# A change to a kernel

A Trainium2 kernel in raw Bass. Each change is traced through the code before it is run; then its result is given, and at the end why.

## The inputs

From the reference program:

~~~python
kernel_name = 'mk_seq_preln_d1_jaxref_r4_d07f15'
_drawn_inputs = setup_inputs
def setup_inputs(seed: int=0):
    np.random.seed(seed)
    _w = jnp.asarray
    def _L0_attn_setup():
        import jax, jax.numpy as jnp
        import numpy as np
        D_MODEL = 256
        NUM_HEADS = 16
        D_HEAD = 64
        N_CTX = 512
        BATCH = 2
        SEQ = 512
        NEG = 10000000000.0
        key = jax.random.key(seed)
        kx, kk, kq, kv, ko = jax.random.split(key, 5)
        s = 1.0 / np.sqrt(D_MODEL)
        x = jax.random.normal(kx, (BATCH, SEQ, D_MODEL), dtype=jnp.float32)
        W_K = jax.random.normal(kk, (NUM_HEADS, D_HEAD, D_MODEL), dtype=jnp.float32) * s
        W_Q = jax.random.normal(kq, (NUM_HEADS, D_HEAD, D_MODEL), dtype=jnp.float32) * s
        W_V = jax.random.normal(kv, (NUM_HEADS, D_HEAD, D_MODEL), dtype=jnp.float32) * s
        W_O = jax.random.normal(ko, (D_MODEL, D_HEAD * NUM_HEADS), dtype=jnp.float32) * s
        return {'x': x, 'W_K': W_K, 'W_Q': W_Q, 'W_V': W_V, 'W_O': W_O}
    _L0_attn_in = _L0_attn_setup()
    def _L0_ffn_setup():
        import jax, jax.numpy as jnp
        import numpy as np
        NUM_EXPERTS = 8
        TOP_K = 2
        D_MODEL = 256
        EXPERT_CAP = 128
        B, S = (4, 512)
        key = jax.random.key(seed)
        ks = jax.random.split(key, 4)
        scale = 1.0 / np.sqrt(D_MODEL)
        x = jax.random.normal(ks[0], (B, S, D_MODEL), dtype=jnp.float32)
        gate_w = jax.random.normal(ks[1], (D_MODEL, NUM_EXPERTS), dtype=jnp.float32) * scale
        w1 = jax.random.normal(ks[2], (NUM_EXPERTS, D_MODEL, EXPERT_CAP), dtype=jnp.float32) * scale
        b1 = jnp.zeros((NUM_EXPERTS, EXPERT_CAP), dtype=jnp.float32)
        w2 = jax.random.normal(ks[3], (NUM_EXPERTS, EXPERT_CAP, D_MODEL), dtype=jnp.float32) * (1.0 / np.sqrt(EXPERT_CAP))
        b2 = jnp.zeros((NUM_EXPERTS, D_MODEL), dtype=jnp.float32)
        return {'x': x, 'gate_w': gate_w, 'w1': w1, 'b1': b1, 'w2': w2, 'b2': b2}
    _L0_ffn_in = _L0_ffn_setup()
    _d = {'L0_attn_x': _L0_attn_in['x'], 'L0_attn_W_K': _L0_attn_in['W_K'], 'L0_attn_W_Q': _L0_attn_in['W_Q'], 'L0_attn_W_V': _L0_attn_in['W_V'], 'L0_attn_W_O': _L0_attn_in['W_O'], 'L0_ffn_gate_w': _L0_ffn_in['gate_w'], 'L0_ffn_w1': _L0_ffn_in['w1'], 'L0_ffn_b1': _L0_ffn_in['b1'], 'L0_ffn_w2': _L0_ffn_in['w2'], 'L0_ffn_b2': _L0_ffn_in['b2']}
    _x0 = _d['L0_attn_x']
    _d['L0_attn_x'] = jax.random.normal(jax.random.fold_in(jax.random.key(seed), 1), (8, 512, 256), dtype=_x0.dtype)
    del _x0
    return _d
def setup_inputs(seed=0):
    import zlib
    import numpy as np
    out = dict(_drawn_inputs(seed))
    spreads = {'L0_ffn_b1': (0.0, 0.1), 'L0_ffn_b2': (0.0, 0.1)}
    factors = {}
    for name, (base, spread) in spreads.items():
        noise = np.random.default_rng([zlib.crc32(name.encode()), seed]).standard_normal(out[name].shape)
        drawn = base * np.exp(spread * noise) if base else spread * noise
        out[name] = jnp.asarray(drawn.astype(out[name].dtype))
    for name, factor in factors.items():
        out[name] = (out[name] * factor).astype(out[name].dtype)
    return out
~~~

## The kernel

This version passes the check below. Parts that the changes do not touch are left out, as marked.

~~~python
from contextlib import ExitStack
import concourse.bass as bass
from concourse import mybir
ALU = mybir.AluOpType
ACT = mybir.ActivationFunctionType
AX = mybir.AxisListType
F32 = mybir.dt.float32
F32R = mybir.dt.float32r
P = 128
BANK = 512
NEG = 10000000000.0
EPS = 1e-5
EULER = 2.718281828459045
FLT_MAX = 3.4028234e38
def span(start, size):
    return bass.ds(start, size)
def wait(eng, sem, b, per_batch, k):
    if isinstance(b, int):
        if b * per_batch + k > 0:
            eng.wait_ge(sem, b * per_batch + k)
    else:
        eng.wait_ge(sem, b * per_batch + k)
def wait_alone(eng, sem, b, per_batch, k, passed):
    wait(eng, sem, b, per_batch, k)
    if not isinstance(b, int):
        eng.sem_inc(passed, 1)
def build_layer(nc, x, wq_t, wk_t, wv_t, wo_t, gate_w, w1, b1_t, w2, b2, out):
    NB, SEQ, D = x.shape
    F = wq_t.shape[1]
    NE, _, CAP = w1.shape
    DH = 64
    NH = F // DH
    NPAIR = NH // 2
    NT = SEQ // P
    NC = D // P
    NG = F // P
    HALF = NPAIR // 2
    SCALE = DH ** -0.5
    SW = P * NT * (NT + 1) // 2
    WSZ = NC * F
    assert SEQ == BANK and CAP == P and NC * F == NG * D == NE * NC * CAP == NE * D
    assert NT == 4 and NPAIR == 8 and NC == 2 and NB % 2 == 0 and NE == 8
    S_AT = [P * t * (t + 1) // 2 for t in range(NT)]
    PT_AT = {0: 0, 1: 512, 3: 896, 2: 1024}
    PT_UNITS = [((0,), 512), ((1, 3), 512), ((2,), 256)]
    SC_UNITS = [((3,), (0,)), ((2,), (0,)), ((1, 0), (0, 256))]
    AUX = 14
    K_V1, K_O1, K_XNT, K_V0, K_O0 = (0, 3, 4, 5), (1, 2), (6, 7), (8, 11, 12, 13), (9, 10)
    def aux_k(b, k):
        if isinstance(b, int) and b == 0 and 0 <= k < 4:
            return 6 + (k == 3)
        return 4 + k - (1 if isinstance(b, int) and b == NB - 1 and k > 8 else 0)
    aux_o1_last = AUX * (NB - 1) + aux_k(NB - 1, K_O0[1]) + 1
    aux_moe = aux_o1_last + 2
    with ExitStack() as ctx:
        def sb(name, shape, dt=F32):
            return ctx.enter_context(nc.sbuf_tensor(name, shape, dt))
        def bank(name):
            return ctx.enter_context(nc.psum_tensor(name, [P, BANK], F32))
        def sem(name):
            return ctx.enter_context(nc.semaphore(name))
# ... lines 62 to 64 left out
        xn = sb("xn", [P, NT, D])
# ... lines 66 to 93 left out
        before = sb("before", [P, NE, NE])
# ... lines 95 to 100 left out
        def w_part(i, part):
            return w_split[:, (2 * i + part) * WSZ:(2 * i + part + 1) * WSZ]
# ... lines 103 to 120 left out
        aux_bank = bank("aux_bank")
        sc_bank = [bank(f"sc_bank{i}") for i in range(3)]
        pt_bank = [bank(f"pt_bank{i}") for i in range(2)]
        z_bank = bank("z_bank")
# ... lines 125 to 142 left out
        xn_ready = sem("xn_ready")
        aux_ready, aux_free = sem("aux_ready"), sem("aux_free")
# ... lines 145 to 150 left out
        sc_masked = sem("sc_masked")
# ... lines 152 to 155 left out
        pt_copied = sem("pt_copied")
        z_ready = sem("z_ready")
        z_hi, z_lo = sem("z_hi"), sem("z_lo")
# ... lines 159 to 173 left out
        gates_hi, gates_lo = sem("gates_hi"), sem("gates_lo")
        pick_ready = sem("pick_ready")
        moe_w_hi, moe_w_lo = sem("moe_w_hi"), sem("moe_w_lo")
        res_ready = sem("res_ready")
        zero_set = sem("zero_set")
# ... lines 179 to 181 left out
        XNT_SLOTS = [(3, 1), (4, 0)]
        V0_SLOTS = [(4, 1), (6, 0), (6, 1), (7, 0)]
        O0_SLOTS = [(5, 0), (5, 1)]
        STATS_SLOT, NORM_SLOT = (0, 0), (1, 0)
        MOE_STATS_SLOT = (4, 1)
        GATES_SLOT, W1_SLOT, W2_SLOT = (3, 1), (6, 0), (7, 0)
        LOGIT_SLOT, LOGIT_BACK_SLOT, SELECT_SLOT = (4, 1), (6, 0), (7, 1)
        def after(slot):
            p, ab = slot
            return (p, 1) if ab == 0 else (p + 1, 0)
        XNT_EXPERTS = [1, 2]
        LOGITS_AT, LOGIT_BACK_AT, SELT_AT = 3, 3, 7
        GATES_AT, SELECT_AT = 5, 6
        ROUTE = 12
        ROUTE_HEAD, ROUTE_GATES, ROUTE_COMPARE, ROUTE_SELECT = 2, 5, 6, 10
        def wait_z_used(eng, b, p):
            if p >= 0:
                wait(eng, aux_ready, b, AUX, aux_k(b, (K_O1 if p < HALF else K_O0)[1]) + 1)
            elif isinstance(b, int):
                wait(eng, aux_ready, b - 1, AUX, aux_k(b - 1, K_O0[1]) + 1)
            else:
                wait(eng, aux_ready, b, AUX, aux_k(b, K_O0[1]) + 1 - AUX)
        block = ctx.enter_context(nc.Block())
        def batches(eng, body):
            with eng.Fori(1, NB - 2, 2) as i:
                body(i, 1)
                body(i + 1, 0)
        def x_tiles(b, t, n):
            return x_sb[:, span(b * (NT * D) + t * D, n * D)]
        w_raw = [buf[:, :, 0:WSZ // 2] for buf in (pt_sb[:, 0], pt_sb[:, 1], s_sb, pt_sb[:, 1])]
        start_bank = [aux_bank, z_bank]
        @block.sync
        def _(sp):
            sp.dma_start(x_tiles(0, 0, NT).rearrange("p (t d) -> p t d", t=NT),
                         x[0].rearrange("(t p) d -> p t d", p=P)).then_inc(d_x0, 16)
            weights = [w.rearrange("(c p) f -> p c f", p=P) for w in (wk_t, wq_t, wv_t)]
            for i in range(3):
                sp.dma_start(w_raw[i], weights[i]).then_inc(d_w[i], 16)
            sp.dma_start(x_tiles(1, 0, NT).rearrange("p (t d) -> p t d", t=NT),
                         x[1].rearrange("(t p) d -> p t d", p=P)).then_inc(d_x1, 16)
            sp.wait_ge(w_lo, 2)
            for c in range(2):
                sp.dma_start(w_raw[3][:, c, :].rearrange("p (g d) -> p g d", g=NG // 2),
                             wo_t[c * (F // 2):(c + 1) * (F // 2), :].rearrange("(g p) d -> p g d", p=P))\
                  .then_inc(d_w[3], 16)
            sp.dma_start(b1_sb[:, :], b1_t).then_inc(d_small, 16)
            sp.wait_ge(const_set, 7)
            sp.dma_start(gate_raw[:, :, 0:NE], gate_w.rearrange("(c p) e -> p c e", p=P)).then_inc(d_small, 16)
            def duplicate(b, per, k, buf):
                wait_alone(sp, kq_lo, b, 2 * per, 2 * k + 1, passed)
                wait(sp, d_dup, b, 32 * per, 32 * k)
                for head, (src, dst) in enumerate(((0, 64), (64, 0))):
                    sp.dma_start(k_dup[dst:dst + 64, buf, head, :, :].bitcast(F32),
                                 k_dup[src:src + 64, buf, head, :, :].bitcast(F32)).then_inc(d_dup, 16)
            def batch(b, first_pair=1, last_pair=NPAIR):
                for p in range(first_pair, last_pair + 1):
                    duplicate(b, NPAIR, p, p % 2)
            duplicate(0, 0, 0, 0)
            batch(0, last_pair=1)
            for b in range(2, NB):
                sp.dma_start(x_tiles(b, 0, NT).rearrange("p (t d) -> p t d", t=NT),
                             x[b].rearrange("(t p) d -> p t d", p=P)).then_inc(d_x, 16)
            batch(0, first_pair=2)
            batches(sp, lambda b, q: batch(b))
            batch(NB - 1, last_pair=NPAIR - 2)
            sp.wait_ge(z_ready, NPAIR * (NB - 1) + HALF)
            for a in range(NT):
                sp.dma_start(w1_raw[:, a, :].rearrange("p (e c h) -> p e c h", e=2, c=NC),
                             w1[2 * a:2 * a + 2].rearrange("e (c p) h -> p e c h", p=P)).then_inc(d_w1, 16)
            sp.wait_ge(zero_set, 1)
            for t in range(NT):
                sp.dma_start(b2_raw[32 * t:32 * t + NE, :], b2).then_inc(d_b2, 16)
            batch(NB - 1, NPAIR - 1, NPAIR - 1)
            sp.wait_ge(moe_w_lo, 1)
            for a in range(NT):
                sp.dma_start(w1_raw[:, a, :].rearrange("p (e d) -> p e d", e=2),
                             w2[2 * a:2 * a + 2].rearrange("e p d -> p e d")).then_inc(d_w2, 16)
            with sp.Fori(0, NB) as m:
                sp.wait_ge(res_ready, 2 * m + 2)
                sp.dma_start(out[span(m, 1)].rearrange("b (t p) d -> p (b t) d", p=P),
                             x_tiles(m, 0, NT).rearrange("p (t d) -> p t d", t=NT)).then_inc(d_out, 16)
            sp.wait_ge(d_out, 16 * NB)
        @block.gpsimd
        def _(pool):
            pool.memset(minus_half[:, :], -0.5).then_inc(const_set, 1)
            pool.memset(euler[:, :], EULER).then_inc(const_set, 1)
            pool.memset(ident[:, :], 0.0).then_inc(const_set, 1)
            pool.memset(mask[:, :], 0.0).then_inc(const_set, 1)
            pool.memset(before[:, :, :], 1.0).then_inc(const_set, 1)
            pool.memset(sel_pad[:, :, :], 0.0).then_inc(const_set, 1)
            pool.memset(gate_raw[:, :, :], 0.0).then_inc(const_set, 1)
            pool.wait_ge(const_set, 7)
            pool.affine_select(out=ident[:, :], in_=ident[:, :], compare_op=ALU.not_equal, fill=1.0,
                               base=0, pattern=[[-1, P]], channel_multiplier=1).then_inc(const_set, 1)
            pool.affine_select(out=mask[:, SEQ - P:SEQ], in_=mask[:, SEQ - P:SEQ], compare_op=ALU.is_ge,
                               fill=-NEG, base=0, pattern=[[-1, P]], channel_multiplier=1).then_inc(const_set, 1)
            pool.affine_select(out=before[:, :, :], in_=before[:, :, :], compare_op=ALU.is_ge, fill=0.0,
                               base=-1, pattern=[[1, NE], [-1, NE]], channel_multiplier=0).then_inc(const_set, 1)
            def rsqrt(c, k):
                wait_alone(pool, ln_step, c, 2, 2 * k + 2, passed)
                pool.tensor_scalar(var_eps[:, :], bn_mv[:, :, 1], EPS, None, ALU.add).then_inc(pool_step, 1)
                wait(pool, pool_step, c, 1, k + 1)
                pool.tensor_tensor(rstd[:, :], var_eps[:, :], minus_half[:, :], ALU.pow).then_inc(rstd_ready, 1)
            def rsqrt_moe(c, k):
                b = c + k
                wait_alone(pool, ln_moe_step, c, 2, 2 * k + 2, passed)
                pool.tensor_scalar(var_moe[:, :], mv_moe[:, :, 1], EPS, None, ALU.add)\
                    .then_inc(moe_pool_step, 1)
                wait(pool, moe_pool_step, c, 2, 2 * k + 1)
                pool.tensor_tensor(rstd_moe[:, span(b * NT, NT)], var_moe[:, :], minus_half[:, :], ALU.pow)\
                    .then_inc(moe_pool_step, 1)
                wait(pool, moe_pool_step, c, 2, 2 * k + 2)
                wait(pool, mean_moe_ready, c, 1, k + 1)
                pool.tensor_tensor(shift_moe[:, span(b * NT, NT)], mean_moe[:, :], rstd_moe[:, span(b * NT, NT)],
                                   ALU.mult).then_inc(rstd_moe_ready, 1)
            def route_exp_part(m, k):
                wait(pool, route_step, m, ROUTE, ROUTE * k + ROUTE_HEAD)
                pool.tensor_tensor(gate[:, :, :].rearrange("p t e -> p (t e)"), euler[:, :],
                                   logit[:, :, :].rearrange("p t e -> p (t e)"), ALU.pow).then_inc(route_exp, 1)
            def batch(b, q):
                rsqrt(b, 1)
                rsqrt_moe(b, -1)
            rsqrt(0, 0)
            for i in (2, 3):
                pool.wait_ge(w_hi, i + 1)
                pool.tensor_tensor(w_part(i, 1).rearrange("p (c f) -> p c f", c=2), w_raw[i],
                                   w_part(i, 0).rearrange("p (c f) -> p c f", c=2).bitcast(F32), ALU.subtract)\
                    .then_inc(vo_lo, 1)
            rsqrt(0, 1)
            batches(pool, batch)
            pool.wait_ge(aux_ready, AUX * (NB - 1) + aux_k(NB - 1, K_XNT[1]) + 1)
            pool.memset(b2_raw, 0.0).then_inc(zero_set, 1)
            rsqrt_moe(NB - 1, -1)
            route_exp_part(0, 0)
            for count, src, hi, lo in ((2, w1_raw, w_part(1, 0).rearrange("p (a n) -> p a n", a=NT),
                                        w_part(1, 1).rearrange("p (a n) -> p a n", a=NT)),
                                       (3, b2_raw, b2s[0], b2s[1])):
                pool.wait_ge(moe_w_hi, count)
                pool.tensor_tensor(lo, src, hi.bitcast(F32), ALU.subtract).then_inc(moe_w_lo, 1)
            rsqrt_moe(NB, -1)
            route_exp_part(0, 1)
            batches(pool, lambda m, q: route_exp_part(m, 1))
        @block.scalar
        def _(act):
            def weight_hi(i, src, dst, landed, count, done):
                act.wait_ge(landed, count)
                act.activation(dst, src, ACT.Copy).then_inc(done, 1)
            def attention_weight_hi(i, count=16):
                weight_hi(i, w_raw[i], w_part(i, 0).rearrange("p (c f) -> p c f", c=2), d_w[i], count, w_hi)
            def xnt_hi(b, per, k, u, buf, bank=aux_bank):
                wait(act, aux_ready, b, per, k + 1)
                act.activation(xnT[:, buf, 0, u, :], bank[:, :], ACT.Copy).then_inc(xn_hi, 1)
            def v_unit(b, k, half, t):
                wait(act, aux_ready, b, AUX, aux_k(b, k) + 1)
                v_copy(half, t, aux_bank)
            def first_v_unit(t):
                act.wait_ge(aux_ready, NC + t + 1)
                v_copy(0, t, start_bank[t % 2])
            def v_copy(half, t, bank):
                act.activation(v_sb[:, t, half * SEQ:(half + 1) * SEQ], bank[:, :], ACT.Copy)\
                   .then_inc(aux_free, 1)
            def k_hi(b, p, buf):
                wait(act, kq_ready, b, 2 * NPAIR, 2 * p + 1)
                wait(act, d_dup, b, 32 * NPAIR, 32 * (p - 1))
                for head in range(2):
                    r = slice(64 * head, 64 * head + 64)
                    last = act.activation(k_dup[r, buf, head, 0, :], kq_bank[r, :], ACT.Copy)
                last.then_inc(kq_hi, 1)
            def q_hi(b, p, buf):
                wait(act, kq_ready, b, 2 * NPAIR, 2 * p + 2)
                for head in range(2):
                    r = slice(64 * head, 64 * head + 64)
                    last = act.activation(q_stk[r, buf, head, :], kq_bank[r, :], ACT.Copy)
                last.then_inc(kq_hi, 1)
            def exps(b, h, order):
                for t in order:
                    wait(act, sc_masked, b, 4 * NH, 4 * h + NT - t)
                    s = s_sb[:, h % 2, S_AT[t]:S_AT[t] + P * (t + 1)]
                    act.activation(s, s, ACT.Exp, bias=neg_max[:, h % 2, t:t + 1], scale=-1.0,
                                   accum_out=row_sum[:, h % 2, t:t + 1]).then_inc(exp_done, 1)
            def pt_copy(b, h, unit):
                n = 3 * h + unit
                wait(act, pt_ready, b, 3 * NH, n + 1)
                tiles, width = PT_UNITS[unit]
                at = PT_AT[tiles[0]]
                pair = h // 2
                if unit == 0:
                    wait(act, z_ready, b, NPAIR, pair - 1)
                act.activation(pt_sb[:, pair % 2, h % 2, at:at + width], pt_bank[n % 2][:, 0:width], ACT.Copy)\
                   .then_inc(pt_copied, 1)
            def z_part(b, p):
                wait(act, z_ready, b, NPAIR, p + 1)
                wait_z_used(act, b, p)
                act.activation(zT[:, 0, p % HALF, :], z_bank[:, :], ACT.Copy).then_inc(z_hi, 1)
            def normalise_moe(c, k, aux, ka, tiles=range(NT)):
                wait(act, norm_step, c, 1, k + 1)
                wait(act, aux_ready, *aux, ka)
                for t in tiles:
                    last = act.activation(xn[:, t, :], x_tiles(c + k, t, 1), ACT.Identity,
# ... lines 381 to 383 left out
            def batch(b, q, first=False, last=False):
                for p in range(NPAIR):
                    for ab in range(2):
                        h = 2 * p + ab
                        slot = (p, ab)
                        if ab == 0 and not (first and p < 2):
                            z_part(b, p - 2)
                        if not (last and p == NPAIR - 1):
                            (k_hi if ab == 0 else q_hi)(b, p + 1, (p + 1) % 2)
                        for half, slots, ks in ((1, V1_SLOTS, K_V1), (0, V0_SLOTS, K_V0)):
                            for t in range(NT):
                                skip = last and half == 0
                                if slot == after(slots[t]) and not skip:
                                    v_unit(b, ks[t], half, t)
                        for u in range(NC):
                            if slot == after(XNT_SLOTS[u]):
                                xnt_hi(b, AUX, aux_k(b, K_XNT[u]), u, 1 - q)
                        if last and slot == after(LOGIT_SLOT):
                            logitT_copy(0, 0, aux_bank)
                        has_prev = not (first and h == 0)
                        if ab == 1:
                            exps(b, h, (3,))
                        if first and h == 3:
                            act.wait_ge(vo_lo, 2)
                        if has_prev:
                            pt_copy(b, h - 1, 0)
                        if ab == 0:
                            exps(b, h, (3,))
                        exps(b, h, (2,))
                        if has_prev:
                            pt_copy(b, h - 1, 1)
                        exps(b, h, (1, 0))
                        if has_prev:
                            pt_copy(b, h - 1, 2)
                        if first and h == 0:
                            for t in (2, 3):
                                first_v_unit(t)
                            attention_weight_hi(3, 32)
                        if last and slot == NORM_SLOT:
                            normalise_moe(0, 0, (b, AUX), aux_k(0, K_XNT[1]) + 1 - AUX)
                        if last:
                            prepare_experts(slot)
            def prepare_experts(slot):
                if slot == GATES_SLOT:
                    weight_hi(2, gate_raw[:, :, :], gates_w[:, 0], d_small, 32, gates_hi)
                    for t in range(NT):
                        r = slice(32 * t, 32 * t + 32)
                        last = act.activation(pick[r, :], ident[r, 32 * t:32 * t + NE], ACT.Copy)
                    last.then_inc(pick_ready, 1)
                if slot == W1_SLOT:
                    weight_hi(0, w1_raw, w_part(0, 0).rearrange("p (a n) -> p a n", a=NT), d_w1, 16 * NT, moe_w_hi)
# ... lines 435 to 437 left out
                if slot == W2_SLOT:
                    weight_hi(1, w1_raw, w_part(1, 0).rearrange("p (a n) -> p a n", a=NT), d_w2, 16 * NT, moe_w_hi)
                    weight_hi(2, b2_raw, b2s[0], d_b2, 16 * NT, moe_w_hi)
            def logitT_copy(m, k, bank):
                wait(act, route_ready, m, 3, 3 * k + 1)
                act.activation(logitT, bank[0:32, :], ACT.Copy).then_inc(logitT_ready, 1)
            attention_weight_hi(0)
            for u in range(NC):
                xnt_hi(0, 0, u, u, 0, start_bank[u])
            attention_weight_hi(1)
            attention_weight_hi(2)
            k_hi(0, 0, 0)
            q_hi(0, 0, 0)
            for t in range(2):
                first_v_unit(t)
            batch(0, 0, first=True)
            batches(act, lambda b, q: batch(b, q))
            batch(NB - 1, 1, last=True)
            z_part(NB, -2)
            for unit in range(3):
                pt_copy(NB, -1, unit)
            z_part(NB, -1)
            def selT_copy(m, k, q):
                wait(act, route_ready, m, 3, 3 * k + 3)
                for t in range(NT):
                    act.activation(selT[q][32 * t:32 * t + 32, t * P:(t + 1) * P],
                                   route_bank[32 * t:32 * t + 32, 0:P], ACT.Copy).then_inc(selT_ready, 1)
            def experts(m, q, last=False):
                for e in range(NE):
                    wait(act, up_ready, m, NE, e + 1)
                    wait(act, h_sel_ready, m, NE, e - 1)
                    act.activation(h_sb[e % 2], up_bank[e % 2][:, :], ACT.Gelu, bias=b1_sb[:, e:e + 1])\
                       .then_inc(h_ready, 1)
                    if not last and e == 0:
                        normalise_moe(m, 1, (m, 2), aux_moe, (0, 1))
                    wait(act, h_sel_ready, m, NE, e + 1)
                    wait(act, y_ready, m, NE, e - 1)
                    act.activation(h_hi[e % 2], h_sel[e % 2], ACT.Copy).then_inc(h_hi_ready, 1)
                    if not last and e == 0:
                        normalise_moe(m, 1, (m, 2), aux_moe, (2, 3))
                    if not last and e in XNT_EXPERTS:
                        u = XNT_EXPERTS.index(e)
                        xnt_hi(m, 2, aux_moe + u, u, 1 - q)
                    if not last and e == LOGITS_AT:
                        logitT_copy(m, 1, route_bank)
                    if not last and e == SELT_AT:
                        selT_copy(m, 1, 1 - q)
            selT_copy(0, 0, 0)
            experts(0, 0)
            batches(act, lambda m, q: experts(m, q))
            experts(NB - 1, 1, last=True)
        @block.vector
        def _(dve):
            def weight_lo(src, hi, dst, ready, count, done):
                dve.wait_ge(ready, count)
                dve.tensor_tensor(dst, src, hi.bitcast(F32), ALU.subtract).then_inc(done, 1)
            def stats(c, k, b):
                for t in range(NT):
                    last = dve.bn_stats(bn_parts[:, t, :], x_tiles(b, t, 1))
                last.then_inc(ln_step, 1)
                wait_alone(dve, ln_step, c, 2, 2 * k + 1, passed)
                for t in range(NT):
                    last = dve.bn_aggr(bn_mv[:, t, :], bn_parts[:, t, :])
                last.then_inc(ln_step, 1)
            def stats_moe(c, k):
                b = c + k
                if isinstance(b, int):
                    dve.wait_ge(rstd_moe_ready, b)
                for t in range(NT):
                    last = dve.bn_stats(bn_parts[:, t, :], x_tiles(b, t, 1))
                last.then_inc(ln_moe_step, 1)
                wait_alone(dve, ln_moe_step, c, 2, 2 * k + 1, passed)
                for t in range(NT):
                    last = dve.bn_aggr(mv_moe[:, t, :], bn_parts[:, t, :])
                last.then_inc(ln_moe_step, 1)
                wait(dve, ln_moe_step, c, 2, 2 * k + 2)
                dve.tensor_scalar(mean_moe[:, :], mv_moe[:, :, 0], -1.0, None, ALU.mult)\
                   .then_inc(mean_moe_ready, 1)
# ... lines 516 to 522 left out
            def normalise(c, k, b, aux, ka):
                wait(dve, rstd_ready, c, 1, k + 1)
                wait(dve, aux_ready, *aux, ka)
                for t in range(NT):
                    last = dve.tensor_scalar(xn[:, t, :], x_tiles(b, t, 1), bn_mv[:, t, 0:1],
                                             rstd[:, t:t + 1], ALU.subtract, ALU.mult)
                last.then_inc(xn_ready, 1)
            def xnt_lo(c, k, u, buf, bank=aux_bank):
                wait(dve, xn_hi, c, 2, 2 * k + u + 1)
                dve.tensor_tensor(xnT[:, buf, 1, u, :], bank[:, :], xnT[:, buf, 0, u, :].bitcast(F32),
                                  ALU.subtract).then_inc(aux_free, 1)
            def k_lo(b, p, buf):
                wait(dve, kq_hi, b, 2 * NPAIR, 2 * p + 1)
                for head in range(2):
                    r = slice(64 * head, 64 * head + 64)
                    last = dve.tensor_tensor(k_dup[r, buf, head, 1, :], kq_bank[r, :],
                                             k_dup[r, buf, head, 0, :].bitcast(F32), ALU.subtract)
                last.then_inc(kq_lo, 1)
            def q_lo(b, p, buf):
                wait(dve, kq_hi, b, 2 * NPAIR, 2 * p + 2)
                for head in range(2):
                    r = slice(64 * head, 64 * head + 64)
# ... lines 545 to 548 left out
            def mask_and_max(b, h):
                wait(dve, pt_ready, b, 3 * NH, 3 * (h - 1))
                for unit, (tiles, cols) in enumerate(SC_UNITS):
                    wait_alone(dve, sc_ready, b, 3 * NH, 3 * h + unit + 1, passed)
                    for t, at in zip(tiles, cols):
                        n = P * (t + 1)
                        dve.tensor_tensor_reduce(
                            out=s_sb[:, h % 2, S_AT[t]:S_AT[t] + n], in0=sc_bank[unit][:, at:at + n],
                            in1=mask[:, SEQ - n:SEQ], scale=-SCALE, scalar=FLT_MAX, op0=ALU.add, op1=ALU.min,
                            accum_out=neg_max[:, h % 2, t:t + 1]).then_inc(sc_masked, 1)
            def divide(b, h):
                for i, (lo_t, hi_t) in enumerate(((2, 4), (0, 2))):
                    wait(dve, exp_done, b, 4 * NH, 4 * h + 2 * i + 2)
                    dve.reciprocal(row_inv[:, h % 2, lo_t:hi_t], row_sum[:, h % 2, lo_t:hi_t]).then_inc(inv_done, 1)
                    wait(dve, inv_done, b, 2 * NH, 2 * h + i + 1)
                    for t in (hi_t - 1, lo_t):
                        s = s_sb[:, h % 2, S_AT[t]:S_AT[t] + P * (t + 1)]
                        last = dve.tensor_scalar(s, s, row_inv[:, h % 2, t:t + 1], None, ALU.mult)
                    last.then_inc(p_ready, 1)
            def z_part(b, p):
                wait(dve, z_hi, b, NPAIR, p + 1)
                dve.tensor_tensor(zT[:, 1, p % HALF, :], z_bank[:, :], zT[:, 0, p % HALF, :].bitcast(F32),
                                  ALU.subtract).then_inc(z_lo, 1)
            def add_output(b, k, b_x, u):
                wait(dve, aux_ready, b, AUX, aux_k(b, k) + 1)
                dve.tensor_tensor(x_tiles(b_x, 2 * u, 2), x_tiles(b_x, 2 * u, 2), aux_bank[:, :], ALU.add)\
                   .then_inc(aux_free, 1)
            def linker(m, k, first):
                step = [first]
                def link(ins):
                    step[0] += 1
                    ins.then_inc(route_step, 1)
                    wait(dve, route_step, m, ROUTE, ROUTE * k + step[0])
                return link, step
            def route_head(m, k, bank):
                link, step = linker(m, k, 0)
                lg = bank[:, 0:P].rearrange("p (t e) -> p t e", t=NT)[:, :, 0:NE]
# ... lines 586 to 618 left out
            def batch(b, q, first=False, last=False):
                for p in range(NPAIR):
                    for ab in range(2):
                        h = 2 * p + ab
                        slot = (p, ab)
                        for slots, ks, b_x in ((O1_SLOTS, K_O1, b - 1), (O0_SLOTS, K_O0, b)):
                            for u in range(2):
                                if slot == after(slots[u]) and not (first and slots == O1_SLOTS):
                                    add_output(b, ks[u], b_x, u)
                        if ab == 0 and not (first and p < 2):
                            z_part(b, p - 2)
                        mask_and_max(b, h)
                        for u in range(NC):
                            if slot == after(XNT_SLOTS[u]):
                                xnt_lo(b, 1, u, 1 - q)
                        if not (last and p == NPAIR - 1):
                            (k_lo if ab == 0 else q_lo)(b, p + 1, (p + 1) % 2)
                        divide(b, h)
                        if slot == STATS_SLOT and not last:
                            if first:
                                dve.wait_ge(d_x1, 16)
                            stats(b, 1, b + 1)
                        if slot == NORM_SLOT and not last:
                            normalise(b, 1, b + 1, (b, AUX), aux_k(0, K_XNT[1]) + 1 - AUX)
                        if slot == NORM_SLOT and last:
                            norm_factors(0, 0)
                        if slot == MOE_STATS_SLOT and first:
                            dve.wait_ge(d_x, 16 * (NB - 2))
                        if slot == MOE_STATS_SLOT and not first:
                            stats_moe(b, -1)
                        if last:
                            prepare_experts(slot)
            def prepare_experts(slot):
                if slot == GATES_SLOT:
                    weight_lo(gate_raw[:, :, :], gates_w[:, 0], gates_w[:, 1], gates_hi, 1, gates_lo)
                if slot == W1_SLOT:
                    weight_lo(w1_raw, w_part(0, 0).rearrange("p (a n) -> p a n", a=NT),
                              w_part(0, 1).rearrange("p (a n) -> p a n", a=NT), moe_w_hi, 1, moe_w_lo)
                if slot == after(LOGIT_BACK_SLOT):
                    route_head(0, 0, aux_bank)
                if slot == SELECT_SLOT:
                    gates(0, 0)
                    compare(0, 0)
                    select(0, 0, 0)
            dve.wait_ge(d_x0, 16)
            stats(0, 0, 0)
            normalise(0, 0, 0, (0, 0), 0)
            for u in range(NC):
                xnt_lo(0, 0, u, 0, start_bank[u])
            for i in range(2):
                weight_lo(w_raw[i], w_part(i, 0).rearrange("p (c f) -> p c f", c=2),
                          w_part(i, 1).rearrange("p (c f) -> p c f", c=2), w_hi, i + 1, w_lo)
            k_lo(0, 0, 0)
            q_lo(0, 0, 0)
            dve.wait_ge(vo_lo, 1)
            dve.wait_ge(const_set, 10)
            batch(0, 0, first=True)
            batches(dve, lambda b, q: batch(b, q))
            batch(NB - 1, 1, last=True)
            z_part(NB, -2)
            z_part(NB, -1)
            for u in range(2):
                dve.wait_ge(aux_ready, aux_o1_last + u + 1)
                dve.tensor_tensor(x_tiles(NB - 1, 2 * u, 2), x_tiles(NB - 1, 2 * u, 2), aux_bank[:, :], ALU.add)\
                   .then_inc(aux_free, 1)
            def result(m, q, k=0, tiles=range(NT)):
                wait(dve, y_ready, m, NE, NE * (k + 1))
                for t in tiles:
                    last = dve.scalar_tensor_tensor(
                        x_tiles(m + k, t, 1), y_bank[t // 2][:, (t % 2) * D:(t % 2) * D + D],
                        tok_w[:, q, t:t + 1], x_tiles(m + k, t, 1), ALU.mult, ALU.add)
                    if t % 2 == 1:
                        last.then_inc(res_ready, 1)
            def experts(m, q, first=False, last=False):
                if not last:
                    norm_factors(m, 1)
                for e in range(NE):
                    if not last and e == XNT_EXPERTS[0] + 1:
                        xnt_lo(m, NB + 1, 0, 1 - q)
                    if not last and e == XNT_EXPERTS[1] + 1:
                        xnt_lo(m, NB + 1, 1, 1 - q)
                    if not last and e == LOGIT_BACK_AT + 1:
                        route_head(m, 1, route_bank)
                    wait(dve, h_ready, m, NE, e + 1)
                    wait(dve, mask_ready, m, NE, e + 1)
                    wait(dve, h_hi_ready, m, NE, e - 1)
                    dve.tensor_tensor(h_sel[e % 2], h_sb[e % 2], mask_bank[e % 2][:, :], ALU.mult)\
                       .then_inc(h_sel_ready, 1)
                    if not first and e == 0:
                        result(m, 1 - q, -1, (0, 1))
                    if first and e == 1:
                        dve.wait_ge(aux_free, aux_moe)
                        stats_moe(NB, -1)
                    if not last and e == SELECT_AT:
                        compare(m, 1)
                    wait(dve, h_hi_ready, m, NE, e + 1)
                    dve.tensor_tensor(h_lo[e % 2], h_sel[e % 2], h_hi[e % 2].bitcast(F32), ALU.subtract)\
                       .then_inc(h_lo_ready, 1)
                    if not first and e == 0:
                        result(m, 1 - q, -1, (2, 3))
                    if not last and e == GATES_AT:
                        gates(m, 1)
                    if not last and e == SELECT_AT:
                        select(m, 1, 1 - q)
            experts(0, 0, first=True)
            batches(dve, lambda m, q: experts(m, q))
            experts(NB - 1, 1, last=True)
            result(NB - 1, 1)
        @block.tensor
        def _(pe):
            def split_product(out_ap, pairs):
                terms = [(s[i], v[j]) for s, v in pairs for i, j in ((0, 0), (0, 1), (1, 0))]
                for n, (s, v) in enumerate(terms):
                    last = pe.matmul(out_ap, s, v, start=(n == 0), stop=(n == len(terms) - 1))
                return last
            def k_or_q(b, p, w, unit, buf, cols):
                wait(pe, kq_lo, b, 2 * NPAIR, 2 * p + unit)
                split_product(kq_bank[:, :],
                              [([w[r][:, c, cols * P:(cols + 1) * P] for r in range(2)],
                                [xnT[:, buf, r, c, :] for r in range(2)]) for c in range(NC)]).then_inc(kq_ready, 1)
            def v_unit(b, k, half, t, buf):
                wait_aux(b, k)
                v_product(half, t, buf, aux_bank)
            def v_product(half, t, buf, bank):
                split_product(bank[:, :],
                              [([xnT[:, buf, r, c, t * P:(t + 1) * P] for r in range(2)],
                                [wv[r][:, c, half * SEQ:(half + 1) * SEQ] for r in range(2)]) for c in range(NC)])\
                    .then_inc(aux_ready, 1)
            def wait_aux(b, k):
                wait(pe, aux_free, b, AUX, aux_k(b, k))
            def xnt_unit(u, bank=aux_bank):
                for t in range(NT):
                    last = pe.transpose(bank[:, t * P:(t + 1) * P], xn[:, t, u * P:(u + 1) * P], ident[:, :])
                last.then_inc(aux_ready, 1)
            def output_unit(u, half):
                for t in (2 * u, 2 * u + 1):
                    last = split_product(aux_bank[:, (t % 2) * D:(t % 2) * D + D],
                                         [([zT[:, r, g, t * P:(t + 1) * P] for r in range(2)],
                                           [wo[r][:, half * HALF + g, :] for r in range(2)]) for g in range(HALF)])
                last.then_inc(aux_ready, 1)
            def scores(b, h):
                p, head = h // 2, h % 2
                if head == 0:
                    wait(pe, kq_lo, b, 2 * NPAIR, 2 * p + 2)
                    wait(pe, d_dup, b, 32 * NPAIR, 32 * (p + 1))
                for unit, (tiles, cols) in enumerate(SC_UNITS):
                    wait(pe, sc_masked, b, 4 * NH, 4 * (h - 1) + (1, 2, 4)[unit])
                    for t, at in zip(tiles, cols):
                        n = P * (t + 1)
                        for part in range(2):
                            last = pe.matmul(sc_bank[unit][:, at:at + n],
                                             q_stk[:, p % 2, head, t * P:(t + 1) * P],
                                             k_dup[:, p % 2, head, part, 0:n], start=(part == 0), stop=(part == 1))
                    last.then_inc(sc_ready, 1)
            def transposes(b, h, units):
                wait(pe, p_ready, b, 2 * NH, 2 * (h + 1))
                for unit in units:
                    n = 3 * h + unit
                    wait(pe, pt_copied, b, 3 * NH, n - 1)
                    at = 0
                    for j in PT_UNITS[unit][0]:
                        for t in range(j, NT):
                            col = S_AT[t] + j * P
                            last = pe.transpose(pt_bank[n % 2][:, at:at + P], s_sb[:, h % 2, col:col + P], ident[:, :])
                            at += P
                    last.then_inc(pt_ready, 1)
            def head_outputs(b, p, keys):
                wait(pe, pt_copied, b, 3 * NH, 6 * p + 4 if keys[0] == 0 else 6 * p + 6)
                if keys[0] == 0:
                    wait(pe, z_lo, b, NPAIR, p)
                    if p == 0:
                        wait(pe, aux_free, b, AUX, 6 if isinstance(b, int) and b == 0 else 4)
                    if p == HALF:
                        wait_aux(b, K_V1[3] + 1)
                for j in keys:
                    for head in range(2):
                        n = SEQ - j * P
                        f = (2 * p + head) % NH * DH
                        last = pe.matmul(z_bank[64 * head:64 * head + 64, j * P:SEQ], v_sb[:, j, f:f + DH],
                                         pt_sb[:, p % 2, head, PT_AT[j]:PT_AT[j] + n],
                                         start=(j == 0), stop=(j == NT - 1))
                if keys[-1] == NT - 1:
                    last.then_inc(z_ready, 1)
            def logitT_unit(m, k, buf, bank):
                split_product(bank[0:32, :], [([gates_w[:, r, c, :] for r in range(2)],
                                               [xnT[:, buf, r, c, :] for r in range(2)])
                                              for c in range(NC)]).then_inc(route_ready, 1)
            def logit_unit(m, k, bank):
                wait_alone(pe, logitT_ready, m, 1, k + 1, passed)
                for t in range(NT):
                    last = pe.transpose(bank[:, 32 * t:32 * t + 32], logitT[:, t * P:(t + 1) * P], ident[0:32, 0:32])
                last.then_inc(route_ready, 1)
            def selT_unit(m, k):
                wait(pe, route_step, m, ROUTE, ROUTE * k + ROUTE_SELECT)
                pe.transpose(route_bank[:, 0:P], sel_pad[:, :, :].rearrange("p t e -> p (t e)"), ident[:, :])\
                  .then_inc(route_ready, 1)
            def up(m, e, q):
                wait(pe, h_ready, m, NE, e - 1)
                split_product(up_bank[e % 2][:, :],
                              [([w1s[r][:, e, c, :] for r in range(2)],
                                [xnT[:, q, r, c, :] for r in range(2)]) for c in range(NC)]).then_inc(up_ready, 1)
            def mask_unit(m, e, q):
                if e == 0:
                    wait(pe, selT_ready, m, NT, NT)
                wait(pe, h_sel_ready, m, NE, e - 1)
                pe.matmul(mask_bank[e % 2][:, :], pick[:, e:e + 1].broadcast_to([P, P]), selT[q],
                          start=True, stop=True).then_inc(mask_ready, 1)
            def down(m, e, q):
                wait(pe, h_lo_ready, m, NE, e + 1)
                for t in range(NT):
                    y = y_bank[t // 2][:, (t % 2) * D:(t % 2) * D + D]
                    if e == 0:
                        if t % 2 == 0:
                            wait(pe, res_ready, m, 2, t // 2 - 1)
                        for r in range(2):
                            pe.matmul(y, selT[q][:, t * P:(t + 1) * P], b2s[r], start=(t % 2 == 0 and r == 0), stop=False)
                    h = [h_hi[e % 2][:, t * P:(t + 1) * P], h_lo[e % 2][:, t * P:(t + 1) * P]]
                    for i, j in ((0, 0), (0, 1), (1, 0)):
                        last = pe.matmul(y, h[i], w2s[j][:, e % NE, :], start=False,
                                         stop=(e % NE == NE - 1 and t % 2 == 1 and i == 1))
                last.then_inc(y_ready, 1)
            def experts(m, q, first=False, last=False):
                for e in range(NE):
                    if not (first and e == 0):
                        up(m, e, q)
                    mask_unit(m, e, q)
                    if not last and e == LOGITS_AT:
                        wait(pe, aux_free, m, 2, aux_moe + 2)
                        logitT_unit(m, 1, 1 - q, route_bank)
                    if not (first and e == 0):
                        down(m, e - 1, q if e > 0 else 1 - q)
                    if not last and e == SELT_AT:
                        selT_unit(m, 1)
                    if not last and e == LOGIT_BACK_AT:
                        logit_unit(m, 1, route_bank)
                    if not last and e in XNT_EXPERTS:
                        u = XNT_EXPERTS.index(e)
                        wait(pe, xn_ready, m, 1, NB + 2)
                        wait(pe, aux_free, m, 2, aux_moe + u)
                        xnt_unit(u)
            def batch(b, q, first=False, last=False):
                for p in range(NPAIR):
                    for ab in range(2):
                        h = 2 * p + ab
                        slot = (p, ab)
                        scores(b, h)
                        if first and h == 0:
                            for t in (2, 3):
                                pe.wait_ge(aux_free, t + 1)
                                v_product(0, t, 0, start_bank[t % 2])
                        if not (first and h == 0):
                            transposes(b, h - 1, (0, 1))
                        if ab == 1 and not (first and p == 0):
                            head_outputs(b, p - 1, (1, 2, 3))
                        for half, slots, ks in ((1, V1_SLOTS, K_V1), (0, V0_SLOTS, K_V0)):
                            for t in range(NT):
                                skip = last and half == 0
                                if slot == slots[t] and not skip:
                                    v_unit(b, ks[t], half, t, 1 - q if half == 0 else q)
                        if not (first and h == 0):
                            transposes(b, h - 1, (2,))
                        if ab == 0 and not (first and p == 0):
                            head_outputs(b, p - 1, (0,))
                        for u in range(NC):
                            if slot == XNT_SLOTS[u]:
                                wait(pe, xn_ready, b, 1, 2)
                                wait_aux(b, K_XNT[u])
                                xnt_unit(u)
                        if last and slot == LOGIT_SLOT:
                            pe.wait_ge(gates_lo, 1)
                            wait_aux(b, K_V0[0])
                            logitT_unit(0, 0, 0, aux_bank)
                        if last and slot == O0_SLOTS[0]:
                            pe.wait_ge(logitT_ready, 1)
                        for half, slots, ks in ((1, O1_SLOTS, K_O1), (0, O0_SLOTS, K_O0)):
                            for u in range(2):
                                if slot == slots[u] and not (first and half == 1):
                                    if first and u == 0:
                                        pe.wait_ge(vo_lo, 2)
                                    wait(pe, z_lo, b, NPAIR, HALF * (1 - half))
                                    wait_aux(b, ks[u])
                                    output_unit(u, half)
                        if last and slot == LOGIT_BACK_SLOT:
                            pe.wait_ge(aux_free, aux_o1_last)
                            logit_unit(0, 0, aux_bank)
                        pair = p + 1 + ab
                        if not (last and pair >= NPAIR):
                            k_or_q(b, pair, (wq, wk)[ab], 1 - ab, q if pair < NPAIR else 1 - q, pair % NPAIR)
            pe.wait_ge(const_set, 8)
            pe.wait_ge(xn_ready, 1)
            for u in range(NC):
                xnt_unit(u, start_bank[u])
            pe.wait_ge(aux_free, NC)
            pe.wait_ge(w_lo, 1)
            k_or_q(0, 0, wk, 0, 0, 0)
            pe.wait_ge(w_lo, 2)
            k_or_q(0, 0, wq, 1, 0, 0)
            pe.wait_ge(vo_lo, 1)
            for t in range(2):
                v_product(0, t, 0, start_bank[t])
            k_or_q(0, 1, wk, 0, 0, 1)
            batch(0, 0, first=True)
            batches(pe, lambda b, q: batch(b, q))
            batch(NB - 1, 1, last=True)
            pe.wait_ge(moe_w_lo, 1)
            up(0, 0, 0)
            transposes(NB, -1, (0, 1, 2))
            head_outputs(NB, -1, (0,))
            head_outputs(NB, -1, (1, 2, 3))
            pe.wait_ge(sc_masked, 4 * NH * NB)
            pe.wait_ge(pt_copied, 3 * NH * NB)
            pe.wait_ge(moe_w_lo, 3)
            pe.wait_ge(pick_ready, 1)
            selT_unit(0, 0)
            for u in range(2):
                pe.wait_ge(z_lo, NPAIR * NB)
                pe.wait_ge(aux_free, aux_o1_last + u)
                output_unit(u, 1)
            experts(0, 0, first=True)
            batches(pe, lambda m, q: experts(m, q))
            experts(NB - 1, 1, last=True)
            down(NB, -1, 1)
def kernel(L0_attn_x, L0_attn_W_K, L0_attn_W_Q, L0_attn_W_V, L0_attn_W_O, L0_ffn_gate_w,
           L0_ffn_w1, L0_ffn_b1, L0_ffn_w2, L0_ffn_b2):
    import numpy as np
    import concourse.bacc as bacc
    from concourse.bass_utils import run_bass_kernel_spmd
    def rows(w):
        w = np.asarray(w)
        return np.ascontiguousarray(w.reshape(-1, w.shape[-1]).T)
    arrays = {
        "x": np.ascontiguousarray(L0_attn_x),
        "wq_t": rows(L0_attn_W_Q),
        "wk_t": rows(L0_attn_W_K),
        "wv_t": rows(L0_attn_W_V),
        "wo_t": np.ascontiguousarray(np.asarray(L0_attn_W_O).T),
        "gate_w": np.ascontiguousarray(L0_ffn_gate_w),
        "w1": np.ascontiguousarray(L0_ffn_w1),
        "b1_t": np.ascontiguousarray(np.asarray(L0_ffn_b1).T),
# ... lines 958 to 961 left out
    args = {k: nc.dram_tensor(k, a.shape, mybir.dt.from_np(a.dtype), kind="ExternalInput").ap()
            for k, a in arrays.items()}
    y = nc.dram_tensor("y", arrays["x"].shape, F32, kind="ExternalOutput").ap()
# ... lines 965 to 968 left out
~~~

## The check

Each version is built for the chip and then run in the instruction-level simulator with its race detector on. The run must end, and the outputs must be finite and agree with the reference within bounds. A version can fail by a data race, a semaphore race, a deadlock, NaN or inf, wrong values, a read of memory that it has not written, or a refusal by the build. The simulator fills memory that was never written with NaN and refuses most reads of bytes that still belong to an earlier tile.

## Change 1, to the kernel above

~~~diff
--- before.py
+++ after.py
@@ -209,7 +209,7 @@
         def x_tiles(b, t, n):
             return x_sb[:, span(b * (NT * D) + t * D, n * D)]
         w_raw = [buf[:, :, 0:WSZ // 2] for buf in (pt_sb[:, 0], pt_sb[:, 1], s_sb, pt_sb[:, 1])]
-        start_bank = [aux_bank, z_bank]
+        start_bank = end_bank = [aux_bank, z_bank]
         @block.sync
         def _(sp):
             sp.dma_start(x_tiles(0, 0, NT).rearrange("p (t d) -> p t d", t=NT),
@@ -456,7 +456,6 @@
             z_part(NB, -2)
             for unit in range(3):
                 pt_copy(NB, -1, unit)
-            z_part(NB, -1)
             def selT_copy(m, k, q):
                 wait(act, route_ready, m, 3, 3 * k + 3)
                 for t in range(NT):
@@ -483,6 +482,8 @@
                     if not last and e == SELT_AT:
                         selT_copy(m, 1, 1 - q)
             selT_copy(0, 0, 0)
+            z_part(NB, -1)
+            act.wait_ge(moe_w_lo, 3)
             experts(0, 0)
             batches(act, lambda m, q: experts(m, q))
             experts(NB - 1, 1, last=True)
@@ -677,10 +678,11 @@
             batch(NB - 1, 1, last=True)
             z_part(NB, -2)
             z_part(NB, -1)
-            for u in range(2):
-                dve.wait_ge(aux_ready, aux_o1_last + u + 1)
-                dve.tensor_tensor(x_tiles(NB - 1, 2 * u, 2), x_tiles(NB - 1, 2 * u, 2), aux_bank[:, :], ALU.add)\
-                   .then_inc(aux_free, 1)
+            def add_last_outputs():
+                for u in range(2):
+                    dve.wait_ge(aux_ready, aux_o1_last + u + 1)
+                    dve.tensor_tensor(x_tiles(NB - 1, 2 * u, 2), x_tiles(NB - 1, 2 * u, 2), end_bank[u][:, :],
+                                      ALU.add).then_inc(aux_free, 1)
             def result(m, q, k=0, tiles=range(NT)):
                 wait(dve, y_ready, m, NE, NE * (k + 1))
                 for t in tiles:
@@ -706,6 +708,8 @@
                        .then_inc(h_sel_ready, 1)
                     if not first and e == 0:
                         result(m, 1 - q, -1, (0, 1))
+                    if first and e == 0:
+                        add_last_outputs()
                     if first and e == 1:
                         dve.wait_ge(aux_free, aux_moe)
                         stats_moe(NB, -1)
@@ -750,9 +754,9 @@
                 for t in range(NT):
                     last = pe.transpose(bank[:, t * P:(t + 1) * P], xn[:, t, u * P:(u + 1) * P], ident[:, :])
                 last.then_inc(aux_ready, 1)
-            def output_unit(u, half):
+            def output_unit(u, half, bank=aux_bank):
                 for t in (2 * u, 2 * u + 1):
-                    last = split_product(aux_bank[:, (t % 2) * D:(t % 2) * D + D],
+                    last = split_product(bank[:, (t % 2) * D:(t % 2) * D + D],
                                          [([zT[:, r, g, t * P:(t + 1) * P] for r in range(2)],
                                            [wo[r][:, half * HALF + g, :] for r in range(2)]) for g in range(HALF)])
                 last.then_inc(aux_ready, 1)
@@ -839,9 +843,12 @@
                 last.then_inc(y_ready, 1)
             def experts(m, q, first=False, last=False):
                 for e in range(NE):
+                    if not (first and e < 2):
+                        up(m, e, q)
+                    if first and e == 1:
+                        pe.wait_ge(aux_free, aux_moe)
                     if not (first and e == 0):
-                        up(m, e, q)
-                    mask_unit(m, e, q)
+                        mask_unit(m, e, q)
                     if not last and e == LOGITS_AT:
                         wait(pe, aux_free, m, 2, aux_moe + 2)
                         logitT_unit(m, 1, 1 - q, route_bank)
@@ -924,16 +931,16 @@
             up(0, 0, 0)
             transposes(NB, -1, (0, 1, 2))
             head_outputs(NB, -1, (0,))
+            pe.wait_ge(sc_masked, 4 * NH * NB)
+            selT_unit(0, 0)
             head_outputs(NB, -1, (1, 2, 3))
-            pe.wait_ge(sc_masked, 4 * NH * NB)
-            pe.wait_ge(pt_copied, 3 * NH * NB)
+            up(0, 1, 0)
+            pe.wait_ge(pick_ready, 1)
+            mask_unit(0, 0, 0)
+            pe.wait_ge(z_lo, NPAIR * NB)
+            for u in range(2):
+                output_unit(u, 1, end_bank[u])
             pe.wait_ge(moe_w_lo, 3)
-            pe.wait_ge(pick_ready, 1)
-            selT_unit(0, 0)
-            for u in range(2):
-                pe.wait_ge(z_lo, NPAIR * NB)
-                pe.wait_ge(aux_free, aux_o1_last + u)
-                output_unit(u, 1)
             experts(0, 0, first=True)
             batches(pe, lambda m, q: experts(m, q))
             experts(NB - 1, 1, last=True)
~~~

### Trace

1. Hunks in order.
 - `end_bank = [aux_bank, z_bank]`: a second name for two existing PSUM banks.
 - ACT tail: `z_part(NB, -1)` moves behind `selT_copy(0, 0, 0)`. It touches `zT`, `z_bank`, `selT`, `route_bank`.
 - ACT: new `act.wait_ge(moe_w_lo, 3)` before `experts(0, 0)`.
 - DVE: the last two additions into `x_sb` become `add_last_outputs`, reading `end_bank[u]`.
 - DVE `experts`: with `first and e == 0` it runs after `h_sel[0]` is written.
 - `output_unit` takes a bank.
 - PE `experts`: for `first`, `up` is skipped at e=0,1 and `mask_unit` at e=0; a wait on `aux_free` for `aux_moe` comes at e=1.
 - PE tail: `selT_unit` moves before the last keys; `up(0, 1, 0)` and `mask_unit(0, 0, 0)` precede the output units; the waits `pt_copied, 3*NH*NB` and `aux_free, aux_o1_last + u` are gone.

2. Are `up` and `mask_unit` each issued once per expert? Ups: (0,0) and (0,1) in the tail, then e=2..7 by `not (first and e < 2)`, so 8. Masks: e=0 in the tail, then 1..7, so 8. The order is ascending, so `up_ready` and `mask_ready` keep their values. Other calls have `first` false and are unchanged.

3. Does removing the `pt_copied` wait free a bank too early? `head_outputs(NB, -1, (1, 2, 3))` waits `6 * p + 6` with p=-1: 48*NB + 0 = 3*NH*NB. That is the removed value, and it precedes `up(0, 1, 0)`. Only `selT_unit` now runs before it, and it writes `route_bank`.

4. Which physical banks are `route_bank`, `up_bank`, `mask_bank`, `y_bank`? Those lines are left out. Eight physical banks exist (aux, three sc, two pt, z, kq), and the seven MoE banks plus aux fill them. `selT_unit` follows `sc_masked, 4*NH*NB`, which clears the sc banks. pt is cleared before `up(0, 1, 0)`. Only z is still busy until `z_lo` reaches NPAIR*NB and then until the second addition. The new `aux_free, aux_moe` wait stands before `mask_unit(0,1)` and `down(0,0)`, so `mask_bank[1]` or a y bank on z would be covered. Only `up_bank[1]` or `mask_bank[0]` on z would be exposed; no printed line shows that mapping.

5. Is `aux_bank` free for output unit 0 without its wait? The last batch's O0 additions were covered at `LOGIT_BACK_SLOT` by `pe.wait_ge(aux_free, aux_o1_last)`. After that `logit_unit` wrote `aux_bank`, read by DVE `route_head(0, 0, aux_bank)`. `selT_unit` waits `route_step` for ROUTE_SELECT = 10, which DVE's `select` reaches after `route_head` in the linked chain. PE is thus behind that read.

6. Is `z_bank` free for output unit 1? `pe.wait_ge(z_lo, NPAIR * NB)` comes first; DVE's last z part waits `z_hi`, so both readers are done. The same wait covers the `zT` reads. In the bank, t=2 then t=3 are groups in disjoint columns, the first finished before the second's start clears bits (the Trainium skill's PSUM page, on written bits). The `start` of `selT_unit` between keys 0 and keys 1..3 clears bits only in its own bank, so z's open groups keep theirs.

7. Does the addition read finished data? `add_last_outputs` waits `aux_ready` at `aux_o1_last + 1` and `+ 2`, one increment per unit. Adds lift `aux_free` to `aux_moe`. `stats_moe(NB, -1)` at e=1 waits `aux_free, aux_moe` before reading x of NB-1, as needed on the same engine.

8. Can the tail deadlock? PE: `selT_unit`, whose inputs come from DVE's slot (7,1). ACT: the pt copies, then `selT_copy` gets route_ready 3, `selT_ready` rises to 4. PE finishes keys 1..3, runs `up(0,1)` (h_ready threshold 0, no wait) and mask 0 (selT_ready 4, pick_ready 1 from slot (3,1)). ACT z part gets `z_ready`; DVE z part follows; `z_lo` is full; PE runs both output units. Nothing there needs a later ACT or DVE item.

9. Next loop: ACT waits `moe_w_lo` 3 from Pool, which needs `moe_w_hi` 3 from ACT slot (7,0), already past. Gelu 0 raises `h_ready`; `normalise_moe` waits norm_step 2 (DVE's `norm_factors(0,1)`, before e=0) and `aux_ready, aux_moe`. DVE writes `h_sel[0]`, adds, then waits `h_hi_ready` 1. ACT's h_hi needs h_sel_ready 1, already given. PE e=1: `aux_free` reaches aux_moe, mask 1, `down(0,0)` on h_lo_ready 1. `up(0,2)` waits h_ready 1. No cycle.

10. Did ACT lose an order through PE's `moe_w_lo` wait? Before, route_ready 3 implied `moe_w_lo` 3, protecting whatever `w1_raw` and `b2_raw` share (the Pool subtractions read them). The new ACT wait of 3 stands before the first Gelu and the first `xn` write. `down(0,0)` reads `w2s` and `b2s` after PE's own wait of 3. `up(0,1)` reads only `w1s`, covered by `moe_w_lo` 1.

11. Is any buffer of the expert phase now written while `zT`, `wo`, `pt_sb` or `v_sb` is read? `h_hi[0]` on ACT follows `normalise_moe`'s wait on `aux_ready, aux_moe`, so the output units are done. `h_lo[0]` follows the additions. `h_sb[0]` follows `z_ready` full, and was never ordered behind the output units before. `h_sel[0]` is newly able to overlap the output units, harmful only if it lies in `zT` or `w_part(3)`. `selT` is newly written before keys 1..3 finish, harmful to them only if it lies in `pt_sb` pair 7 or `v_sb`'s upper half. The allocations are left out; no printed line puts either there.

12. Does `route_bank` get rewritten too early? Its next write is at e=3, after mask 0 waited `selT_ready` 4.

13. Weighing: every printed dependence removed has a replacement, and the counts agree. The riskiest new access is output unit 1 into `z_bank`, closed by `pe.wait_ge(z_lo, NPAIR * NB)`, with its later reuse held by the `aux_free, aux_moe` wait. The remaining doubt is aliasing of `selT`, `h_sel` and the MoE banks in unprinted lines, where a mistake would be a data race. The forecast is a pass.

Verdict before the run: it passes the check (chance of passing: 77 in 100).

### Result

The version passed the check.

## Why change 1 passed

A near version failed with a data race:

~~~text
RaceCondition: Single-core race (core 0)
WRITE(xn) without proper synchronization with prior op READ(xn) which is Pool instruction #58, but this WRITE is only synchronized with Pool instructions through #56.
Prior Instruction I-444 :  PL TensorTensor wait:S[moe_w_hi]>=3 out=[dt.float32r@w_split_set+8448:[[16384, 128], [1, 256]]] in=[dt.float32@xn_set+768:[[1024, 128], [1, 256]], dt.float32@w_split_set+8192:[[16384, 128], [1, 256]]] op=AluOpType.subtract  update:S[moe_w_lo]++1
[cut]
~~~

From that version to this one:

~~~diff
--- before.py
+++ after.py
@@ -484,4 +484,5 @@
             selT_copy(0, 0, 0)
             z_part(NB, -1)
+            act.wait_ge(moe_w_lo, 3)
             experts(0, 0)
             batches(act, lambda m, q: experts(m, q))
~~~

The change moves `pe.wait_ge(moe_w_lo, 3)` from before the last two output units to after them. That wait had also ordered ACT. In the kernel before the change, `route_ready` 3 and `aux_ready` at `aux_moe` could be signalled only after PE had seen `moe_w_lo` 3. ACT's first `xn` write in `experts(0, 0)` was therefore behind both Pool subtractions. After the move neither signal implies it, and the other wait in `normalise_moe`, `norm_step`, likely reaches back only to earlier Pool work. Its setter is left out.

`act.wait_ge(moe_w_lo, 3)` before `experts(0, 0)` restores the order. DVE signals the first `moe_w_lo` increment and Pool the other two, the last for `b2_raw`.

The near version differs by that line alone. Its message names the Pool subtraction waiting `moe_w_hi` 3, which reads `xn_set+768` and updates `moe_w_lo`. This is the `b2_raw` step, Pool #58, while the write to `xn` is ordered only through #56. The writer is not printed; it is likely ACT's `normalise_moe(m, 1, (m, 2), aux_moe, (2, 3))`.

The rule comes from the message and the code: a write must be ordered behind the last read of the same bytes, and a wait that reached another engine through a third must be replaced when it moves, where a later write on that engine relied on it.

On a chip. No chip run of this version is shown, and a pass in the simulator leaves that open.

The trace in hindsight. The forecast was right. Step 10 decided it: it asked whether ACT had lost an order through PE's `moe_w_lo` wait, and it named the new ACT wait as standing before the first `xn` write. The near run confirms exactly that. Step 13 ranks output unit 1 into `z_bank` as riskiest instead; the near run shows that the `xn` write also hung on a single line.

Step 4 is too narrow where it says that only `up_bank[1]` or `mask_bank[0]` on z would be exposed: `selT_unit` now runs before the full `pt_copied` wait and before z's last keys, so `route_bank` on a pt bank or on z would be exposed too, and its allocation is left out. 

Steps 4 and 11 rested on left-out allocations, step 5 partly on the left-out `select`, and step 9 on `norm_factors`. The pass settles, for the simulator, the doubts about `up_bank[1]`, `mask_bank[0]`, `selT` and `h_sel` sharing memory still in use.

To carry over. When a wait on one engine moves behind instructions whose semaphores other engines wait on, list what those engines had inherited from it, and check that each later write over a staging buffer still waits for its last reader.
